# First full version of a post-norm attention + ternary SwiGLU layer: five hand-synchronised engine programs on an eight-slot software pipeline over 16 sequences

A Trainium2 kernel in raw Bass, reviewed for correctness before it was run.

## The reference

~~~python
import numpy as np
import jax
import jax.numpy as jnp
def _softmax(x, axis=-1):
    return jax.nn.softmax(x, axis=axis)
def _gelu(x):
    return jax.nn.gelu(x, approximate=True)
def _silu(x):
    return jax.nn.silu(x)
def _sigmoid(x):
    return jax.nn.sigmoid(x)
def _layernorm(x, axis=-1, eps=1e-05):
    m = jnp.mean(x, axis=axis, keepdims=True)
    v = jnp.var(x, axis=axis, keepdims=True)
    return (x - m) / jnp.sqrt(v + eps)
def _scatter_add(tgt, idx, src, axis=0):
    return tgt.at[idx].add(src)
def _segment_sum(src, seg, n):
    return jax.ops.segment_sum(src, seg, n)
kernel_name = 'mk_seq_postln_d1_jaxref_r8_ff2d49'
def setup_inputs(seed: int=0):
    np.random.seed(seed)
    _w = jnp.asarray
    def _L0_attn_setup():
        import jax, jax.numpy as jnp
        import numpy as np
        B, S, D = (2, 256, 256)
        H, G = (16, 4)
        HD = D // H
        KV = HD * G
        key = jax.random.key(seed)
        ks = jax.random.split(key, 5)
        scale = 1.0 / np.sqrt(D)
        return {'x': jax.random.normal(ks[0], (B, S, D), dtype=jnp.float32), 'Wqkv': jax.random.normal(ks[1], (D, D + 2 * KV), dtype=jnp.float32) * scale, 'bqkv': jax.random.normal(ks[2], (D + 2 * KV,), dtype=jnp.float32) * 0.01, 'Wout': jax.random.normal(ks[3], (D, D), dtype=jnp.float32) * scale, 'bout': jax.random.normal(ks[4], (D,), dtype=jnp.float32) * 0.01}
    _L0_attn_in = _L0_attn_setup()
    def _L0_ffn_setup():
        import jax, jax.numpy as jnp
        import numpy as np
        GROUP_SIZE = 64
        def ternary_quant(w_fp32, g=GROUP_SIZE):
            w = w_fp32.astype(jnp.bfloat16)
            w_g = w.reshape(-1, g)
            scale = jnp.clip(jnp.mean(jnp.abs(w_g), axis=-1, keepdims=True), 1e-08, None)
            q = jnp.clip(jnp.round(w_g / scale), -1, 1)
            w_hat = (q * scale).reshape(w.shape)
            return w + jax.lax.stop_gradient(w_hat - w)
        def rms_norm(x):
            eps = jnp.finfo(x.dtype).eps.astype(jnp.float32)
            xf = x.astype(jnp.float32)
            inv = jax.lax.rsqrt(jnp.mean(xf * xf, axis=-1, keepdims=True) + eps)
            return (xf * inv).astype(x.dtype)
        key = jax.random.key(seed)
        k1, k2, k3 = jax.random.split(key, 3)
        B, S, D = (2, 256, 256)
        H = 4 * D
        x = jax.random.normal(k1, (B, S, D), dtype=jnp.float32).astype(jnp.bfloat16)
        w_gate_up = jax.random.normal(k2, (2 * H, D), dtype=jnp.float32) * 0.02
        w_proj = jax.random.normal(k3, (D, H), dtype=jnp.float32) * 0.02
        return {'x': x, 'w_gate_up': w_gate_up, 'w_proj': w_proj}
    _L0_ffn_in = _L0_ffn_setup()
    _d = {'L0_attn_x': _L0_attn_in['x'], 'L0_attn_Wqkv': _L0_attn_in['Wqkv'], 'L0_attn_bqkv': _L0_attn_in['bqkv'], 'L0_attn_Wout': _L0_attn_in['Wout'], 'L0_attn_bout': _L0_attn_in['bout'], 'L0_ffn_w_gate_up': _L0_ffn_in['w_gate_up'], 'L0_ffn_w_proj': _L0_ffn_in['w_proj']}
    _x0 = _d['L0_attn_x']
    _d['L0_attn_x'] = jax.random.normal(jax.random.fold_in(jax.random.key(seed), 1), (16, 256, 256), dtype=_x0.dtype)
    del _x0
    return _d
def reference(L0_attn_x, L0_attn_Wqkv, L0_attn_bqkv, L0_attn_Wout, L0_attn_bout, L0_ffn_w_gate_up, L0_ffn_w_proj):
    def _L0_attn_ref(x, Wqkv, bqkv, Wout, bout):
        import jax, jax.numpy as jnp
        import numpy as np
        B, S, D = (2, 256, 256)
        H, G = (16, 4)
        HD = D // H
        KV = HD * G
        b, s, _ = x.shape
        qkv = x @ Wqkv + bqkv
        q, k, v = jnp.split(qkv, [D, D + KV], axis=-1)
        q = q.reshape(b, s, H, HD)
        k = jnp.tile(k.reshape(b, s, G, HD), (1, 1, H // G, 1))
        v = jnp.tile(v.reshape(b, s, G, HD), (1, 1, H // G, 1))
        scores = jnp.einsum('bqhd,bkhd->bhqk', q, k) / HD
        prob = jax.nn.softmax(scores, axis=-1)
        out = jnp.einsum('bhqk,bkhd->bqhd', prob, v).reshape(b, s, D)
        return out @ Wout + bout
    def _L0_ffn_ref(x, w_gate_up, w_proj):
        import jax, jax.numpy as jnp
        import numpy as np
        GROUP_SIZE = 64
        def ternary_quant(w_fp32, g=GROUP_SIZE):
            w = w_fp32.astype(jnp.bfloat16)
            w_g = w.reshape(-1, g)
            scale = jnp.clip(jnp.mean(jnp.abs(w_g), axis=-1, keepdims=True), 1e-08, None)
            q = jnp.clip(jnp.round(w_g / scale), -1, 1)
            w_hat = (q * scale).reshape(w.shape)
            return w + jax.lax.stop_gradient(w_hat - w)
        def rms_norm(x):
            eps = jnp.finfo(x.dtype).eps.astype(jnp.float32)
            xf = x.astype(jnp.float32)
            inv = jax.lax.rsqrt(jnp.mean(xf * xf, axis=-1, keepdims=True) + eps)
            return (xf * inv).astype(x.dtype)
        wq_gu = ternary_quant(w_gate_up)
        gu = jnp.einsum('bsd,hd->bsh', x, wq_gu)
        gate, up = jnp.split(gu, 2, axis=-1)
        h = jax.nn.silu(gate) * up
        hn = rms_norm(h)
        wq_p = ternary_quant(w_proj)
        return jnp.einsum('bsh,dh->bsd', hn, wq_p)
    x = L0_attn_x
    x = _layernorm(x + _L0_attn_ref(x, L0_attn_Wqkv, L0_attn_bqkv, L0_attn_Wout, L0_attn_bout), axis=-1)
    x = _layernorm(x + _L0_ffn_ref(x, L0_ffn_w_gate_up, L0_ffn_w_proj), axis=-1)
    return x
_drawn_inputs = setup_inputs
def setup_inputs(seed=0):
    import zlib
    import numpy as np
    out = dict(_drawn_inputs(seed))
    spreads = {}
    factors = {'L0_attn_bqkv': 5.485, 'L0_attn_bout': 5.462}
    for name, (base, spread) in spreads.items():
        noise = np.random.default_rng([zlib.crc32(name.encode()), seed]).standard_normal(out[name].shape)
        drawn = base * np.exp(spread * noise) if base else spread * noise
        out[name] = jnp.asarray(drawn.astype(out[name].dtype))
    for name, factor in factors.items():
        out[name] = (out[name] * factor).astype(out[name].dtype)
    return out
~~~

## The kernel

A first version; none has passed the check yet.

The kernel runs the whole layer with the five engine programs software-pipelined at eight slots per sequence. The steady state is a hardware loop of two sequences per trip, between an unrolled head and tail. Values are split into float32r high and low parts so that fast matmuls keep near-fp32 accuracy. The softmax shift enters the score matmul as two extra contraction rows, and the denominators come from ones appended to V. Ternary weights are quantised and transposed once, at the start.

~~~python
from contextlib import ExitStack
import concourse.bass as bass
from concourse import mybir
ALU = mybir.AluOpType
ACT = mybir.ActivationFunctionType
AX = mybir.AxisListType
F32 = mybir.dt.float32
F32R = mybir.dt.float32r
BF16 = mybir.dt.bfloat16
P = 128
B, S, D = 16, 256, 256
H, G, HD = 16, 4, 16
KV = G * HD
F = 4 * D
TT = S // P
DT = D // P
FT = F // P
Q_GROUP = 64
LN_EPS = 1e-5
RMS_EPS = 2.0 ** -23
SLOTS = 8
LOAD_X, X_T, PROJ_Q, PROJ_K, SAVE_QK, STACK_QK, MAX0, PROJ_V = 0, 1, 2, 2, 3, 4, 6, 8
SHIFT_T = (11, 15)
EXP0 = 13
PV0 = EXP0 + 1
PV_COPY = (PV0 + 3, PV0 + 7)
PV_T = (20, 22)
LOAD_RES, ADD_BOUT, ATT_T, PROJ_O, LN1_APPLY, X1_T = 23, 24, 24, 25, 26, 27
FFN0 = 28
DOWN0 = FFN0 + 1
SUM_SQ, LN2_STATS, LN2_APPLY = 37, 38, 39
Y_COPY = DOWN0 + 7
STORE = 39
LAST = SLOTS * B + STORE
LOOP_FROM, BODY = 48, 2 * SLOTS
LOOPS = (SLOTS * B - LOOP_FROM) // BODY
def first_head(c):
    return 8 * (c // 4) + c % 4
def quadrant(g, i):
    return 2 * (g % 2) + i
class Step:
    def __init__(self, b, s, it):
        self.b, self.s, self.it = b, s, it
        self.par = b % 2
    def count(self, per, extra):
        v = per * self.b + extra
        return v if self.it is None else self.it * (2 * per) + v
    def count2(self, per, extra):
        v = per * (self.b // 2) + extra
        return v if self.it is None else self.it * per + v
    def seq(self):
        return self.b if self.it is None else self.it * 2 + self.b
class Slot:
    def __init__(self, t, it=None):
        self.t, self.it = t, it
    def once(self, offset):
        if (self.t - offset) % SLOTS:
            return None
        return self.chunk(offset)
    def chunk(self, offset):
        b, s = divmod(self.t - offset, SLOTS)
        if self.it is None and not 0 <= b < B:
            return None
        return Step(b, s, self.it)
def wait(eng, sem, value):
    if isinstance(value, int):
        if value > 0:
            eng.wait_ge(sem, value)
    else:
        eng.wait_ge(sem, value)
def run_slots(eng, slot):
    for t in range(LOOP_FROM):
        slot(Slot(t))
    with eng.Fori(0, LOOPS) as it:
        for t in range(BODY):
            slot(Slot(LOOP_FROM + t, it))
    for t in range(LOOP_FROM + BODY * LOOPS, LAST):
        slot(Slot(t))
def previous_use(slot, position, uses):
    for back in range(slot.t + 1):
        earlier = Slot(slot.t - back, slot.it)
        for use in sorted(uses, key=lambda u: -u[1]):
            st = earlier.once(use[0])
            if st and (back or use[1] < position):
                return st, use
    return None
def postln_layer(nc, x, Wqkv, bqkv, Wout, bout, w_gate_up, w_proj, out):
    ctx = ExitStack()
    with ctx:
        def sb(name, shape, dt=F32):
            return ctx.enter_context(nc.sbuf_tensor(name, shape, dt))
        def ps(name, shape, dt=F32):
            return ctx.enter_context(nc.psum_tensor(name, shape, dt))
        def sem(name):
            return ctx.enter_context(nc.semaphore(name))
        NGU = 2 * F // P
        wgu_raw = sb("wgu_raw", [P, NGU, D])
        wp_raw = sb("wp_raw", [P, DT, F])
        NG = (NGU * D + DT * F) // Q_GROUP
        CG = F // Q_GROUP
        w_bf = sb("w_bf", [P, 2, CG, Q_GROUP], BF16)
        w_abs = sb("w_abs", [P, 2, CG, Q_GROUP], BF16)
        w_sign = sb("w_sign", [P, 2, CG, Q_GROUP], BF16)
        w_hat = sb("w_hat", [P, NG, Q_GROUP], BF16)
        w_sum = sb("w_sum", [P, NG])
        w_scale = sb("w_scale", [P, NG], BF16)
        w_half = sb("w_half", [P, NG], BF16)
        wguT = sb("wguT", [P, DT, 2 * F], F32R)
        wpT = sb("wpT", [P, FT, D], F32R)
        wqkv = sb("wqkv", [P, DT, D + 2 * KV])
        wqkv_p = [sb(f"wqkv_{n}", [P, DT, D + 2 * KV], F32R) for n in ("hi", "lo")]
        wo = sb("wo", [P, DT, D])
        wo_p = [sb(f"wo_{n}", [P, DT, D], F32R) for n in ("hi", "lo")]
        bq = sb("bq", [P, DT])
        bq_s = sb("bq_s", [P, DT])
        bk = sb("bk", [KV, 1])
        bv = sb("bv", [P, KV])
        bo = sb("bo", [P, D])
        ident = sb("ident", [P, P])
        ident_bf = sb("ident_bf", [P, P], BF16)
        ones = sb("ones", [P, 1])
        minus_half = sb("minus_half", [P, TT])
        ln_eps = sb("ln_eps", [P, TT])
        xn = sb("xn", [P, 2, TT, D])
        xT = [sb(f"xT_{n}", [P, DT, S], F32R) for n in ("hi", "lo")]
        q_f = sb("q_f", [P, DT, S])
        q_p = sb("q_p", [P, 2, DT, S], F32R)
        k_f = sb("k_f", [KV, S])
        k_p = sb("k_p", [KV, 2, S], F32R)
        q_dram = nc.dram_tensor("q_dram", [2, 2, D, S], F32)
        k_dram = nc.dram_tensor("k_dram", [2, 2, KV, S], F32)
        SROWS = 4 * HD
        XROWS = SROWS + 2
        q_st = sb("q_st", [XROWS, 2, H, S], F32R)
        k_st = sb("k_st", [XROWS, 2, G, S], F32R)
        v_ones = sb("v_ones", [P, 2, TT, G, 2 * HD])
        row_max = sb("row_max", [P, 2, H * TT])
        shift_p = [[sb(f"shift{h}_{n}", [H * TT // 2, P], F32R) for n in ("hi", "lo")] for h in range(2)]
        probs = sb("probs", [P, 2, TT, 2, S])
        pv_sb = sb("pv_sb", [P, 2, S])
        den_r = sb("den_r", [P, 2 * TT * 4])
        att = sb("att", [P, TT, D])
        attT = [sb(f"attT_{n}", [P, DT, S], F32R) for n in ("hi", "lo")]
        res = sb("res", [P, 2, TT, D])
        r1 = sb("r1", [P, TT, D])
        st1 = sb("st1", [P, TT, 6])
        mv1 = sb("mv1", [P, TT, 2])
        ve1 = sb("ve1", [P, TT])
        rstd1 = sb("rstd1", [P, TT])
        x1 = sb("x1", [P, 2, TT, D])
        x1T = [sb(f"x1T_{n}", [P, 2, DT, S], F32R) for n in ("hi", "lo")]
        tanh = sb("tanh", [P, 2, S])
        gated = sb("gated", [P, 2, S])
        h_f = sb("h_f", [P, 2, S])
        h_p = [sb(f"h_{n}", [P, 2, S], F32R) for n in ("hi", "lo")]
        h_sq = sb("h_sq", [P, 2, S])
        sq_sum = sb("sq_sum", [P, 2, S])
        y_sb = sb("y_sb", [P, TT, D])
        ms = sb("ms", [P, TT])
        inv = sb("inv", [P, TT])
        r2 = sb("r2", [P, TT, D])
        st2 = sb("st2", [P, TT, 6])
        mv2 = sb("mv2", [P, TT, 2])
        ve2 = sb("ve2", [P, TT])
        rstd2 = sb("rstd2", [P, TT])
        y_out = sb("y_out", [P, 2, TT, D])
        max_ps = ps("max_ps", [P, 2 * TT, S])
        exp_ps = ps("exp_ps", [P, TT, 2 * S])
        ffn_ps = ps("ffn_ps", [P, 2, S])
        down_ps = ps("down_ps", [P, TT, D])
        pv_ps = ps("pv_ps", [P, 2, S])
        misc_ps = ps("misc_ps", [P, 512])
        w_loaded = [sem(f"w_loaded{i}") for i in range(3)]
        consts_made, k_ones = sem("consts_made"), sem("k_ones")
        w_act, w_red, w_dve, w_tr, w_ev = sem("w_act"), sem("w_red"), sem("w_dve"), sem("w_tr"), sem("w_ev")
        w_split_hi, w_split = sem("w_split_hi"), sem("w_split")
        x_loaded = [sem(f"x_loaded{i}") for i in range(2)]
        res_loaded = [sem(f"res_loaded{i}") for i in range(2)]
        xT_made, xT_hi, xT_lo = sem("xT_made"), sem("xT_hi"), sem("xT_lo")
        q_made, q_copied, q_lo = sem("q_made"), sem("q_copied"), sem("q_lo")
        k_made, k_copied, k_lo = sem("k_made"), sem("k_copied"), sem("k_lo")
        v_made, v_copied = sem("v_made"), sem("v_copied")
        qk_saved = [sem(f"qk_saved{i}") for i in range(2)]
        qk_stacked = [sem(f"qk_stacked{i}") for i in range(2)]
        max_scored, max_taken = sem("max_scored"), sem("max_taken")
        shift_turned, shift_split = sem("shift_turned"), sem("shift_split")
        shift_hi = sem("shift_hi")
        shift_loaded = [sem(f"shift_loaded{i}") for i in range(2)]
        exp_scored, exp_done = sem("exp_scored"), sem("exp_done")
        pv_done, pv_copied, pv_turned = sem("pv_done"), sem("pv_copied"), sem("pv_turned")
        den_done, att_done = sem("den_done"), sem("att_done")
        att_turned, attT_hi, attT_lo = sem("att_turned"), sem("attT_hi"), sem("attT_lo")
        bout_added, o_made = sem("bout_added"), sem("o_made")
        r1_done, bn1_done, var1_done, ve1_done, rstd1_done, x1_done = (
            sem("r1_done"), sem("bn1_done"), sem("var1_done"), sem("ve1_done"), sem("rstd1_done"), sem("x1_done"))
        x1_turned, x1T_hi, x1T_lo = sem("x1_turned"), sem("x1T_hi"), sem("x1T_lo")
        ffn_made, tanh_done, gated_done, h_done = sem("ffn_made"), sem("tanh_done"), sem("gated_done"), sem("h_done")
        h_hi, h_squared, h_lo, h_summed = sem("h_hi"), sem("h_squared"), sem("h_lo"), sem("h_summed")
        down_done, y_copied, sq_summed, ms_done, inv_done = (
            sem("down_done"), sem("y_copied"), sem("sq_summed"), sem("ms_done"), sem("inv_done"))
        r2_done, bn2_done, var2_done, ve2_done, rstd2_done, y_done = (
            sem("r2_done"), sem("bn2_done"), sem("var2_done"), sem("ve2_done"), sem("rstd2_done"), sem("y_done"))
        waited, sp_waited = sem("waited"), sem("sp_waited")
        stored = [sem(f"stored{i}") for i in range(2)]
        GPT = D // Q_GROUP
        chunks = [(wgu_raw[:, 4 * c:4 * c + 4, :], 4 * c * GPT, 4 * GPT) for c in range(NGU // 4)]
        chunks += [(wp_raw[:, c:c + 1, :], (NGU * D + c * F) // Q_GROUP, F // Q_GROUP) for c in range(DT)]
        NCH = len(chunks)
        turns = []
        for r in range(NGU):
            if r % 2 == 0:
                turns.append((r // 4, [(w_hat, ((r + a) * D + k * P), ("gu", k, (r + a) * P)) for k in range(DT) for a in range(2)],
                              wguT[:, :, r * P:(r + 2) * P]))
        for k in range(0, FT, 2):
            turns.append((NCH - 1, [(w_hat, NGU * D + r * F + (k + a) * P, None) for a in range(2) for r in range(DT)],
                          wpT[:, k:k + 2, :]))
        block = ctx.enter_context(nc.Block())
        @block.sync
        def _(sp):
            sp.dma_start(xn[:, 0], x[0].rearrange("(t p) d -> p t d", p=P)).then_inc(x_loaded[0], 16)
            sp.dma_start(wqkv[:], Wqkv.rearrange("(t p) n -> p t n", p=P)).then_inc(w_loaded[0], 16)
            for g in range(G):
                for i in range(2):
                    at, row = 64 * (g // 2) + HD * quadrant(g, i), HD * (g + 4 * i)
                    sp.dma_start(wo[at:at + HD], Wout.rearrange("(h r) n -> r h n", h=2)[row:row + HD]
                                 ).then_inc(w_loaded[0], 16)
            with nc.allow_non_contiguous_dma("bias columns"):
                sp.dma_start(bq[:], bqkv[0:D].rearrange("(t p) -> p t", p=P)).then_inc(w_loaded[0], 16)
                sp.dma_start(bk[:], bqkv[D:D + KV].rearrange("(p o) -> p o", o=1)).then_inc(w_loaded[0], 16)
            sp.dma_start(bv[:], bqkv[D + KV:D + 2 * KV].partition_broadcast(P)).then_inc(w_loaded[0], 16)
            sp.dma_start(bo[:], bout.partition_broadcast(P)).then_inc(w_loaded[0], 16)
            sp.dma_start(wgu_raw[:], w_gate_up.rearrange("(t p) d -> p t d", p=P)).then_inc(w_loaded[1], 16)
            sp.dma_start(wp_raw[:], w_proj.rearrange("(t p) d -> p t d", p=P)).then_inc(w_loaded[2], 16)
            def sp_wait(semaphore, value):
                wait(sp, semaphore, value)
                if not isinstance(value, int):
                    sp.sem_inc(sp_waited, 1)
            def slot(n):
                for half in range(2):
                    if st := n.once(SHIFT_T[half]):
                        sp_wait(shift_split, st.count(2, half + 1))
                        for part in range(2):
                            sp.dma_start(
                                q_st[SROWS + part:SROWS + part + 1, st.par, half * H // 2:(half + 1) * H // 2, :]
                                .bitcast(F32), shift_p[half][part][:].bitcast(F32)).then_inc(shift_loaded[half], 16)
                if st := n.once(SAVE_QK):
                    sp_wait(q_lo, st.count(1, 1))
                    sp_wait(k_lo, st.count(1, 1))
                    sp_wait(qk_stacked[st.par], st.count2(128, 0))
                    sp.dma_start(q_dram[st.par].rearrange("a (m p) t -> p a m t", p=P), q_p[:].bitcast(F32)
                                 ).then_inc(qk_saved[st.par], 16)
                    sp.dma_start(k_dram[st.par].rearrange("a p t -> p a t"), k_p[:].bitcast(F32)
                                 ).then_inc(qk_saved[st.par], 16)
                if st := n.once(STACK_QK):
                    sp_wait(qk_saved[st.par], st.count2(32, 32))
                    sp_wait(exp_scored, st.count(8, -8))
                    for c in range(4):
                        sp.dma_start(
                            k_st[c * HD:(c + 1) * HD, st.par].bitcast(F32),
                            k_dram[st.par, c % 2].rearrange("(g d) t -> d g t", d=HD)).then_inc(qk_stacked[st.par], 16)
                        sp.dma_start(
                            q_st[c * HD:(c + 1) * HD, st.par].bitcast(F32),
                            q_dram[st.par, c // 2].rearrange("(h d) t -> d h t", d=HD)
                        ).then_inc(qk_stacked[st.par], 16)
                if (st := n.once(LOAD_X)) and not (st.it is None and st.b == 0):
                    sp_wait(xT_made, st.count(1, -1))
                    sp.dma_start(xn[:, st.par], x[st.seq()].rearrange("(t p) d -> p t d", p=P)
                                 ).then_inc(x_loaded[st.par], 16)
                if st := n.once(LOAD_RES):
                    sp_wait(r1_done, st.count(1, -1))
                    sp.dma_start(res[:, st.par], x[st.seq()].rearrange("(t p) d -> p t d", p=P)
                                 ).then_inc(res_loaded[st.par], 16)
                if st := n.once(STORE):
                    sp_wait(y_done, st.count(TT, TT))
                    sp.dma_start(out[st.seq()].rearrange("(t p) d -> p t d", p=P), y_out[:, st.par]
                                 ).then_inc(stored[st.par], 16)
            run_slots(sp, slot)
            for i in range(2):
                sp.wait_ge(stored[i], 16 * B // 2)
        @block.tensor
        def _(pe):
            def products(dst, lhs, rhs, start=True, stop=True):
                pairs = list(zip(lhs, rhs))
                for i, (a, b) in enumerate(pairs):
                    last = pe.matmul(dst, a, b, start=start and i == 0, stop=stop and i == len(pairs) - 1)
                return last
            pe.wait_ge(consts_made, 3)
            for n, (chunk, blocks, _) in enumerate(turns):
                pe.wait_ge(w_dve, 5 * (chunk + 1))
                if n:
                    pe.wait_ge(w_ev, n)
                for i, (w, at, _) in enumerate(blocks):
                    flat = w[:].rearrange("p g e -> p (g e)")
                    last = pe.transpose(misc_ps[:].bitcast(BF16)[:, i * P:(i + 1) * P], flat[:, at:at + P], ident_bf[:])
                last.then_inc(w_tr, 1)
            pe.wait_ge(w_ev, len(turns))
            pe.wait_ge(w_split, 2)
            pe.wait_ge(k_ones, 1)
            misc_users = [
                (PROJ_V, 0, v_copied, 1, 1), (ATT_T, 1, attT_lo, 1, 1), (X_T, 0, xT_lo, 1, 1), (PROJ_O, 1, r1_done, 1, 1),
                (PROJ_Q, 0, q_copied, 1, 1), (PROJ_K, 1, k_copied, 1, 1), (SHIFT_T[0], 0, shift_split, 2, 1),
                (X1_T, 1, x1T_lo, 1, 1), (PV_T[0], 0, att_done, 4, 2), (SUM_SQ, 0, ms_done, 1, 1),
                (PV_T[1], 0, att_done, 4, 4), (SHIFT_T[1], 0, shift_split, 2, 2)]
            def use_misc(n, pos):
                if found := previous_use(n, pos, misc_users):
                    st, (_, _, released, per, extra) = found
                    wait(pe, released, st.count(per, extra))
            def max_scores(st):
                wait(pe, qk_stacked[st.par], st.count2(128, 128))
                wait(pe, max_taken, st.count(8, st.s))
                for i in range(2):
                    head = first_head(st.s) + 4 * i
                    for t in range(TT):
                        last = pe.matmul(max_ps[:, 2 * i + t, :], q_st[0:SROWS, st.par, head, t * P:(t + 1) * P],
                                         k_st[0:SROWS, st.par, st.s % 4, :], start=True, stop=True)
                last.then_inc(max_scored, 1)
            def exp_scores(st):
                wait(pe, shift_loaded[st.s // 4], st.count(32, 32))
                wait(pe, exp_done, st.count(8, st.s))
                for t in range(TT):
                    last = pe.matmul(exp_ps[:, t, :], k_st[:, st.par, st.s % 4, t * P:(t + 1) * P],
                                     q_st[:, st.par, first_head(st.s):first_head(st.s) + 5:4, :], start=True, stop=True)
                last.then_inc(exp_scored, 1)
            def gate_up(st):
                wait(pe, x1T_lo, st.count(1, 1))
                wait(pe, h_done, st.count(8, st.s))
                for half in range(2):
                    c = half * F + st.s * P
                    last = products(ffn_ps[:, half, :],
                                    [wguT[:, k, c:c + P] for k in range(DT) for _ in range(2)],
                                    [x1T[a][:, st.par, k, :] for k in range(DT) for a in range(2)])
                last.then_inc(ffn_made, 1)
            def down(st):
                wait(pe, h_lo, st.count(8, st.s + 1))
                wait(pe, h_hi, st.count(8, st.s + 1))
                if st.s == 0:
                    wait(pe, y_copied, st.count(1, 0))
                for t in range(TT):
                    for a in range(2):
                        last = pe.matmul(down_ps[:, t, :], h_p[a][:, st.s % 2, t * P:(t + 1) * P], wpT[:, st.s, :],
                                         start=(st.s == 0 and t == 0 and a == 0), stop=(st.s == FT - 1 and a == 1),
                                         skip_group_check=True)
                last.then_inc(down_done, 1)
            def times_v(st):
                wait(pe, exp_done, st.count(8, st.s + 1))
                wait(pe, v_copied, st.count(1, 1))
                if st.s % 4 == 0:
                    wait(pe, pv_copied, st.count(2, st.s // 4))
                g = st.s % 4
                for t in range(TT):
                    for i in range(2):
                        r = 32 * quadrant(g, i)
                        last = pe.matmul(pv_ps[r:r + 32, g // 2, :], v_ones[:, st.par, t, g, :],
                                         probs[:, st.s % 2, t, i, :], start=(t == 0), stop=(t == TT - 1),
                                         tile_position=(0, r))
                last.then_inc(pv_done, 1)
            def turn(src, done):
                for i, blk in enumerate(src):
                    last = pe.transpose(misc_ps[:, i * P:(i + 1) * P], blk, ident[:])
                last.then_inc(done, 1)
            def slot(n):
                if st := n.chunk(MAX0):
                    max_scores(st)
                if st := n.chunk(EXP0):
                    exp_scores(st)
                if st := n.chunk(FFN0):
                    gate_up(st)
                if st := n.once(PROJ_V):
                    use_misc(n, 0)
                    wait(pe, xT_lo, st.count(1, 1))
                    for t in range(TT):
                        last = products(misc_ps[:, t * KV:(t + 1) * KV],
                                        [xT[a][:, k, t * P:(t + 1) * P] for k in range(DT) for a in range(2) for _ in range(2)],
                                        [wqkv_p[c][:, k, D + KV:D + 2 * KV] for k in range(DT) for _ in range(2) for c in range(2)])
                    last.then_inc(v_made, 1)
                if st := n.once(X_T):
                    use_misc(n, 0)
                    wait(pe, x_loaded[st.par], st.count2(16, 16))
                    turn([xn[:, st.par, t, k * P:(k + 1) * P] for k in range(DT) for t in range(TT)], xT_made)
                if st := n.once(PROJ_Q):
                    use_misc(n, 0)
                    wait(pe, xT_lo, st.count(1, 1))
                    for m in range(DT):
                        last = products(misc_ps[:, m * S:(m + 1) * S],
                                        [wqkv_p[c][:, k, m * P:(m + 1) * P] for k in range(DT) for c in range(2) for _ in range(2)],
                                        [xT[a][:, k, :] for k in range(DT) for _ in range(2) for a in range(2)])
                    last.then_inc(q_made, 1)
                for half in range(2):
                    if st := n.once(SHIFT_T[half]):
                        use_misc(n, 0)
                        wait(pe, max_taken, st.count(8, 4 * half + 4))
                        pe.transpose(misc_ps[0:H * TT // 2, 0:P], row_max[:, st.par, half * H:(half + 1) * H], ident[:]
                                     ).then_inc(shift_turned, 1)
                    if st := n.once(PV_T[half]):
                        use_misc(n, 0)
                        wait(pe, pv_copied, st.count(2, half + 1))
                        turn([pv_sb[:, g, t * P:(t + 1) * P] for g in range(2) for t in range(TT)], pv_turned)
                if st := n.once(SUM_SQ):
                    use_misc(n, 0)
                    wait(pe, h_summed, st.count(FT - 1, FT - 1))
                    for t in range(TT):
                        last = pe.matmul(misc_ps[:, t:t + 1], sq_sum[:, st.par, t * P:(t + 1) * P], ones[:],
                                         start=True, stop=True)
                    last.then_inc(sq_summed, 1)
                if st := n.chunk(PV0):
                    times_v(st)
                if st := n.once(ATT_T):
                    use_misc(n, 1)
                    wait(pe, att_done, st.count(4, 4))
                    turn([att[:, t, m * P:(m + 1) * P] for m in range(DT) for t in range(TT)], att_turned)
                if st := n.once(PROJ_O):
                    use_misc(n, 1)
                    wait(pe, attT_lo, st.count(1, 1))
                    for t in range(TT):
                        last = products(misc_ps[:, t * D:(t + 1) * D],
                                        [attT[a][:, m, t * P:(t + 1) * P] for m in range(DT) for a in range(2) for _ in range(2)],
                                        [wo_p[c][:, m, :] for m in range(DT) for _ in range(2) for c in range(2)])
                    last.then_inc(o_made, 1)
                if st := n.once(PROJ_K):
                    use_misc(n, 1)
                    last = products(misc_ps[0:KV, 0:S],
                                    [wqkv_p[c][:, k, D:D + KV] for k in range(DT) for c in range(2) for _ in range(2)],
                                    [xT[a][:, k, :] for k in range(DT) for _ in range(2) for a in range(2)])
                    last.then_inc(k_made, 1)
                if st := n.once(X1_T):
                    use_misc(n, 1)
                    wait(pe, x1_done, st.count(TT, TT))
                    turn([x1[:, st.par, t, k * P:(k + 1) * P] for k in range(DT) for t in range(TT)], x1_turned)
                if st := n.chunk(DOWN0):
                    down(st)
            run_slots(pe, slot)
        @block.scalar
        def _(act):
            for c, (raw, g0, ng) in enumerate(chunks):
                act.wait_ge(w_loaded[1 if c < NCH - DT else 2], 16)
                if c >= 2:
                    act.wait_ge(w_dve, 5 * (c - 1))
                flat = w_bf[:, c % 2].rearrange("p g e -> p (g e)")
                act.activation(flat, raw.rearrange("p a b -> p (a b)"), ACT.Identity).then_inc(w_act, 1)
                act.wait_ge(w_act, 3 * c + 1)
                act.activation(w_abs[:, c % 2].rearrange("p g e -> p (g e)"), flat, ACT.Abs).then_inc(w_act, 1)
                act.activation(w_sign[:, c % 2].rearrange("p g e -> p (g e)"), flat, ACT.Sign).then_inc(w_act, 1)
            act.wait_ge(w_loaded[0], 16 * 13)
            act.activation(wqkv_p[0][:], wqkv[:], ACT.Identity).then_inc(w_split_hi, 1)
            act.activation(wo_p[0][:], wo[:], ACT.Identity).then_inc(w_split_hi, 1)
            act.activation(bq_s[:], bq[:], ACT.Identity, scale=1.0 / HD).then_inc(w_split_hi, 1)
            act.wait_ge(w_split_hi, 3)
            def high(dst, src):
                return act.activation(dst, src, ACT.Identity)
            def slot(n):
                if st := n.chunk(EXP0):
                    wait(act, exp_scored, st.count(8, st.s + 1))
                    wait(act, pv_done, st.count(8, st.s - 1))
                    act.activation(probs[:, st.s % 2], exp_ps[:], ACT.Exp).then_inc(exp_done, 1)
                if st := n.chunk(FFN0):
                    wait(act, ffn_made, st.count(8, st.s + 1))
                    wait(act, gated_done, st.count(8, st.s - 1))
                    act.activation(tanh[:, st.s % 2, :], ffn_ps[:, 0, :], ACT.Tanh, scale=0.5).then_inc(tanh_done, 1)
                if st := n.once(X_T):
                    wait(act, xT_made, st.count(1, 1))
                    wait(act, v_made, st.count(1, 0))
                    high(xT[0][:], misc_ps[:].rearrange("p (k t) -> p k t", k=DT)).then_inc(xT_hi, 1)
                if st := n.once(PROJ_Q):
                    wait(act, q_made, st.count(1, 1))
                    wait(act, q_lo, st.count(1, 0))
                    if st.it is not None or st.b > 0:
                        wait(act, qk_saved[1 - st.par], Step(st.b - 1, 0, st.it).count2(32, 32))
                    for m in range(DT):
                        for dst in (q_f[:, m, :], q_p[:, 0, m, :]):
                            last = act.activation(dst, misc_ps[:, m * S:(m + 1) * S], ACT.Identity,
                                                  bias=bq_s[:, m:m + 1], scale=1.0 / HD)
                    last.then_inc(q_copied, 1)
                if st := n.once(X1_T):
                    wait(act, x1_turned, st.count(1, 1))
                    wait(act, ffn_made, st.count(8, -8))
                    high(x1T[0][:, st.par], misc_ps[:].rearrange("p (k t) -> p k t", k=DT)).then_inc(x1T_hi, 1)
                if st := n.once(ATT_T):
                    wait(act, att_turned, st.count(1, 1))
                    wait(act, o_made, st.count(1, 0))
                    high(attT[0][:], misc_ps[:].rearrange("p (k t) -> p k t", k=DT)).then_inc(attT_hi, 1)
                if st := n.once(PROJ_K):
                    wait(act, k_made, st.count(1, 1))
                    wait(act, k_lo, st.count(1, 0))
                    for dst in (k_f[:], k_p[:, 0, :]):
                        last = act.activation(dst, misc_ps[0:KV, 0:S], ACT.Identity, bias=bk[:, 0:1])
                    last.then_inc(k_copied, 1)
                if st := n.chunk(FFN0):
                    wait(act, h_done, st.count(8, st.s + 1))
                    wait(act, down_done, st.count(8, st.s - 1))
                    high(h_p[0][:, st.s % 2, :], h_f[:, st.s % 2, :]).then_inc(h_hi, 1)
                    if st.s == 0:
                        wait(act, sq_summed, st.count(1, -1))
                        dst = sq_sum[:, st.par, :]
                    else:
                        wait(act, h_summed, st.count(FT - 1, max(st.s - 2, 0)))
                        dst = h_sq[:, st.s % 2, :]
                    act.activation(dst, h_f[:, st.s % 2, :], ACT.Square).then_inc(h_squared, 1)
                for half in range(2):
                    if st := n.once(PV_COPY[half]):
                        wait(act, pv_done, st.count(8, 4 * half + 4))
                        wait(act, pv_turned, st.count(2, half))
                        act.activation(pv_sb[:], pv_ps[:], ACT.Identity).then_inc(pv_copied, 1)
                if st := n.once(Y_COPY):
                    wait(act, down_done, st.count(8, 8))
                    wait(act, r2_done, st.count(TT, 0))
                    act.activation(y_sb[:], down_ps[:], ACT.Identity).then_inc(y_copied, 1)
            run_slots(act, slot)
        @block.vector
        def _(dve):
            dve.memset(k_st[SROWS:XROWS].bitcast(F32), 1.0).then_inc(k_ones, 1)
            nd = 0
            for c, (_, g0, ng) in enumerate(chunks):
                gs = slice(g0, g0 + ng)
                dve.wait_ge(w_act, 3 * c + 3)
                dve.tensor_reduce(w_sum[:, gs], w_abs[:, c % 2], AX.X, ALU.add).then_inc(w_red, 1)
                dve.wait_ge(w_red, 3 * c + 1)
                dve.tensor_scalar(w_scale[:, gs], w_sum[:, gs], 1.0 / Q_GROUP, 1e-8, ALU.mult, ALU.max).then_inc(w_red, 1)
                dve.wait_ge(w_red, 3 * c + 2)
                dve.tensor_scalar(w_half[:, gs], w_scale[:, gs], 0.5, None, ALU.mult).then_inc(w_red, 1)
                dve.wait_ge(w_red, 3 * c + 3)
                half = w_half[:, gs].unsqueeze(2).broadcast_to([P, ng, Q_GROUP])
                scale = w_scale[:, gs].unsqueeze(2).broadcast_to([P, ng, Q_GROUP])
                hat = w_hat[:, gs, :]
                for a, b, op in ((w_abs[:, c % 2], half, ALU.is_gt), (hat, scale, ALU.mult), (hat, w_sign[:, c % 2], ALU.mult),
                                 (hat, w_bf[:, c % 2], ALU.subtract), (hat, w_bf[:, c % 2], ALU.add)):
                    if nd:
                        dve.wait_ge(w_dve, nd)
                    dve.tensor_tensor(hat, a, b, op).then_inc(w_dve, 1)
                    nd += 1
            for n, (_, blocks, dst) in enumerate(turns):
                dve.wait_ge(w_tr, n + 1)
                dve.tensor_copy(dst, misc_ps[:].bitcast(BF16)[:, 0:4 * P].rearrange("p (k t) -> p k t", k=2)
                                ).then_inc(w_ev, 1)
            dve.wait_ge(w_split_hi, 2)
            dve.tensor_tensor(wqkv_p[1][:], wqkv[:], wqkv_p[0][:].bitcast(F32), ALU.subtract).then_inc(w_split, 1)
            dve.tensor_tensor(wo_p[1][:], wo[:], wo_p[0][:].bitcast(F32), ALU.subtract).then_inc(w_split, 1)
            def low(dst, src, hi):
                return dve.tensor_tensor(dst, src, hi.bitcast(F32), ALU.subtract)
            def misc2():
                return misc_ps[:].rearrange("p (k t) -> p k t", k=2)
            def slot(n):
                if st := n.once(LN2_STATS):
                    wait(dve, inv_done, st.count(1, 1))
                    wait(dve, y_copied, st.count(1, 1))
                    for t in range(TT):
                        dve.scalar_tensor_tensor(r2[:, t, :], y_sb[:, t, :], inv[:, t:t + 1], x1[:, st.par, t, :],
                                                 ALU.mult, ALU.add).then_inc(r2_done, 1)
                    for t in range(TT):
                        wait(dve, r2_done, st.count(TT, t + 1))
                        dve.bn_stats(st2[:, t, :], r2[:, t, :]).then_inc(bn2_done, 1)
                    wait(dve, bn2_done, st.count(TT, TT))
                    dve.sem_inc(waited, 1)
                    for t in range(TT):
                        dve.bn_aggr(mv2[:, t, :], st2[:, t, :]).then_inc(var2_done, 1)
                if st := n.once(LN2_APPLY):
                    wait(dve, rstd2_done, st.count(1, 1))
                    wait(dve, stored[st.par], st.count2(16, 0))
                    for t in range(TT):
                        dve.tensor_scalar(y_out[:, st.par, t, :], r2[:, t, :], mv2[:, t, 0:1], rstd2[:, t:t + 1],
                                          ALU.subtract, ALU.mult).then_inc(y_done, 1)
                if st := n.once(LN1_APPLY):
                    wait(dve, rstd1_done, st.count(1, 1))
                    for t in range(TT):
                        dve.tensor_scalar(x1[:, st.par, t, :], r1[:, t, :], mv1[:, t, 0:1], rstd1[:, t:t + 1],
                                          ALU.subtract, ALU.mult).then_inc(x1_done, 1)
                if st := n.chunk(MAX0):
                    wait(dve, max_scored, st.count(8, st.s + 1))
                    if st.s == 0:
                        wait(dve, shift_turned, st.count(2, -2))
                    head = first_head(st.s)
                    dve.tensor_reduce(row_max[:, st.par].rearrange("p (h t) -> p h t", t=TT)[:, head:head + 5:4, :],
                                      max_ps[:].rearrange("p (i t) k -> p i t k", i=2), AX.X, ALU.max
                                      ).then_inc(max_taken, 1)
                if st := n.chunk(FFN0):
                    wait(dve, tanh_done, st.count(8, st.s + 1))
                    dve.scalar_tensor_tensor(gated[:, st.s % 2, :], tanh[:, st.s % 2, :], 1.0, ffn_ps[:, 0, :],
                                             ALU.add, ALU.mult).then_inc(gated_done, 1)
                    wait(dve, gated_done, st.count(8, st.s + 1))
                    wait(dve, h_lo, st.count(8, st.s - 1))
                    wait(dve, h_squared, st.count(8, st.s - 1))
                    dve.tensor_tensor(h_f[:, st.s % 2, :], gated[:, st.s % 2, :], ffn_ps[:, 1, :], ALU.mult
                                      ).then_inc(h_done, 1)
                if st := n.once(PROJ_V):
                    wait(dve, v_made, st.count(1, 1))
                    wait(dve, pv_done, st.count(8, -8))
                    for t in range(TT):
                        last = dve.tensor_tensor(
                            v_ones[:, st.par, t, :, 0:HD],
                            misc_ps[:, t * KV:(t + 1) * KV].rearrange("p (g d) -> p g d", g=G),
                            bv[:].rearrange("p (g d) -> p g d", g=G), ALU.add)
                    last.then_inc(v_copied, 1)
                if st := n.once(X_T):
                    wait(dve, xT_hi, st.count(1, 1))
                    low(xT[1][:], misc2(), xT[0][:]).then_inc(xT_lo, 1)
                if st := n.once(PROJ_K):
                    wait(dve, k_copied, st.count(1, 1))
                    low(k_p[:, 1, :], k_f[:], k_p[:, 0, :]).then_inc(k_lo, 1)
                for half in range(2):
                    if st := n.once(SHIFT_T[half]):
                        src = misc_ps[0:H * TT // 2, 0:P]
                        hi, lo = shift_p[half]
                        wait(dve, shift_turned, st.count(2, half + 1))
                        wait(dve, shift_loaded[half], st.count(32, 0))
                        dve.tensor_scalar(hi[:], src, -1.0, None, ALU.mult).then_inc(shift_hi, 1)
                        wait(dve, shift_hi, st.count(2, half + 1))
                        dve.scalar_tensor_tensor(lo[:], src, -1.0, hi[:].bitcast(F32), ALU.mult, ALU.subtract
                                                 ).then_inc(shift_split, 1)
                    if st := n.once(PV_T[half]):
                        pv = misc_ps[:].rearrange("p (g t j e) -> p g t j e", g=2, t=TT, j=4)
                        rec = den_r[:].rearrange("p (g t j) -> p g t j", g=2, t=TT)
                        wait(dve, pv_turned, st.count(2, half + 1))
                        wait(dve, att_done, st.count(4, 2 * half))
                        dve.reciprocal(rec.rearrange("p g t j -> p (g t) j"),
                                       pv.rearrange("p g t j e -> p (g t) j e")[:, :, :, HD]).then_inc(den_done, 1)
                        wait(dve, den_done, st.count(2, half + 1))
                        if half == 0:
                            wait(dve, att_turned, st.count(1, 0))
                        for i in range(2):
                            last = dve.tensor_tensor(
                                att[:].rearrange("p t (h i j d) -> p t h i j d", h=2, i=2, j=4)[:, :, half, i],
                                pv[:, i, :, :, 0:HD],
                                rec[:, i].unsqueeze(3).broadcast_to([P, TT, 4, HD]), ALU.mult).then_inc(att_done, 1)
                        last
                if st := n.once(SUM_SQ):
                    wait(dve, sq_summed, st.count(1, 1))
                    dve.tensor_scalar(ms[:], misc_ps[:, 0:TT], 1.0 / F, 4.0 * RMS_EPS, ALU.mult, ALU.add
                                      ).then_inc(ms_done, 1)
                if st := n.once(ATT_T):
                    wait(dve, attT_hi, st.count(1, 1))
                    low(attT[1][:], misc2(), attT[0][:]).then_inc(attT_lo, 1)
                if st := n.once(PROJ_O):
                    wait(dve, o_made, st.count(1, 1))
                    wait(dve, bout_added, st.count(1, 1))
                    dve.tensor_tensor(r1[:], misc2(), res[:, st.par], ALU.add).then_inc(r1_done, 1)
                    wait(dve, r1_done, st.count(1, 1))
                    for t in range(TT):
                        dve.bn_stats(st1[:, t, :], r1[:, t, :]).then_inc(bn1_done, 1)
                    wait(dve, bn1_done, st.count(TT, TT))
                    dve.sem_inc(waited, 1)
                    for t in range(TT):
                        dve.bn_aggr(mv1[:, t, :], st1[:, t, :]).then_inc(var1_done, 1)
                if st := n.once(X1_T):
                    wait(dve, x1T_hi, st.count(1, 1))
                    low(x1T[1][:, st.par], misc2(), x1T[0][:, st.par]).then_inc(x1T_lo, 1)
            run_slots(dve, slot)
        @block.gpsimd
        def _(pool):
            pool.memset(ident[:], 0.0).then_inc(consts_made, 1)
            pool.memset(ones[:], 1.0)
            pool.memset(minus_half[:], -0.5)
            pool.memset(ln_eps[:], LN_EPS)
            pool.memset(v_ones[:], 1.0)
            pool.wait_ge(consts_made, 1)
            pool.affine_select(out=ident[:], in_=ident[:], compare_op=ALU.not_equal, fill=1.0, base=0,
                               pattern=[[-1, P]], channel_multiplier=1).then_inc(consts_made, 1)
            pool.wait_ge(consts_made, 2)
            pool.tensor_copy(ident_bf[:], ident[:]).then_inc(consts_made, 1)
            def rsqrt(dst, src, done):
                pool.tensor_tensor(dst, src, minus_half[:], ALU.pow).then_inc(done, 1)
            def slot(n):
                if st := n.chunk(FFN0):
                    wait(pool, h_hi, st.count(8, st.s + 1))
                    wait(pool, down_done, st.count(8, st.s - 1))
                    pool.tensor_tensor(h_p[1][:, st.s % 2, :], h_f[:, st.s % 2, :],
                                       h_p[0][:, st.s % 2, :].bitcast(F32), ALU.subtract).then_inc(h_lo, 1)
                    if st.s:
                        wait(pool, h_squared, st.count(8, st.s + 1))
                        wait(pool, h_summed, st.count(FT - 1, st.s - 1))
                        pool.tensor_tensor(sq_sum[:, st.par, :], sq_sum[:, st.par, :], h_sq[:, st.s % 2, :], ALU.add
                                           ).then_inc(h_summed, 1)
                if st := n.once(PROJ_Q):
                    wait(pool, q_copied, st.count(1, 1))
                    pool.tensor_tensor(q_p[:, 1], q_f[:], q_p[:, 0].bitcast(F32), ALU.subtract).then_inc(q_lo, 1)
                if st := n.once(ADD_BOUT):
                    wait(pool, res_loaded[st.par], st.count2(16, 16))
                    for t in range(TT):
                        last = pool.tensor_tensor(res[:, st.par, t, :], res[:, st.par, t, :], bo[:], ALU.add)
                    last.then_inc(bout_added, 1)
                if st := n.once(PROJ_O):
                    wait(pool, var1_done, st.count(TT, TT))
                    pool.tensor_tensor(ve1[:], mv1[:, :, 1], ln_eps[:], ALU.add).then_inc(ve1_done, 1)
                    wait(pool, ve1_done, st.count(1, 1))
                    rsqrt(rstd1[:], ve1[:], rstd1_done)
                if st := n.once(SUM_SQ):
                    wait(pool, ms_done, st.count(1, 1))
                    rsqrt(inv[:], ms[:], inv_done)
                if st := n.once(LN2_STATS):
                    wait(pool, var2_done, st.count(TT, TT))
                    pool.tensor_tensor(ve2[:], mv2[:, :, 1], ln_eps[:], ALU.add).then_inc(ve2_done, 1)
                    wait(pool, ve2_done, st.count(1, 1))
                    rsqrt(rstd2[:], ve2[:], rstd2_done)
            run_slots(pool, slot)
_INS = ["L0_attn_x", "L0_attn_Wqkv", "L0_attn_bqkv", "L0_attn_Wout", "L0_attn_bout", "L0_ffn_w_gate_up",
        "L0_ffn_w_proj"]
def kernel(**inputs):
    import numpy as _np
    import concourse.bacc as _bacc
    from concourse import mybir as _mybir
    from concourse.bass_utils import run_bass_kernel_spmd as _run
    nc = _bacc.Bacc("TRN2", target_bir_lowering=False, num_devices=1)
    arrays, args = {}, []
    for name in _INS:
        a = _np.ascontiguousarray(inputs[name])
        arrays[f"in_{name}_dram"] = a
        args.append(nc.dram_tensor(f"in_{name}_dram", a.shape, _mybir.dt.from_np(a.dtype), kind="ExternalInput").ap())
    out = nc.dram_tensor("out_0_dram", (B, S, D), _mybir.dt.float32, kind="ExternalOutput").ap()
    postln_layer(nc, *args, out)
    r = _run(nc, [arrays], core_ids=[0])
    return r.results[0]["out_0_dram"]
~~~

## The check

The check is the build for the chip, then a run in the instruction-level simulator with its race detector on. The run must end, and the outputs must be finite and agree with the reference within bounds. The ways it can end:

A. it passes
B. a data race: two accesses to the same memory (SBUF, PSUM or DRAM) that nothing orders, a PSUM bank conflict among them
C. a semaphore race: a wait that different increments can meet, or an increment or clear that is not ordered with a wait and can change what the wait sees
D. deadlock or hang: instructions wait on each other for ever, whether the build finds the cycle, the simulator stops, or the run times out
E. NaN or inf turns up in an output or on the way
F. wrong values: finite, but they differ from the reference by more than the check allows
G. a read of memory that was never written or still holds another tile's data, or an access out of bounds
H. the build refuses the kernel: no space, an operand or instruction that the hardware rules do not allow, or a check of the builder such as low-precision accumulation
I. the chip stops the program with an error

## The review, before the run

**Loop bookkeeping.** `LOOP_FROM` is 48 and `LOOPS` is 5, so the loop covers slots 48 to 127 and the tail begins at 128. In the loop the smallest sequence index is 2 (offset 39 at t=55) and the largest is 7+2·4=15. `count` advances by 2·per a trip and `count2` by per, which suits per-parity semaphores. The last store is at 8·15+39=159, below `LAST`=167.

**misc_ps (one bank, twelve users).** Modulo eight, the users are PROJ_V/ATT_T, X_T/PROJ_O, PROJ_Q/PROJ_K, SHIFT0/X1_T, PV_T0, SUM_SQ, PV_T1 and SHIFT1. No position is taken twice. `previous_use` finds the user just before, and each release is the last reader's semaphore (`att_done` at 4b+2 and 4b+4, `shift_split` at 2b+1 and 2b+2). Where ACT and DVE both read the bank, the `_hi` semaphore separates them.

**Other PSUM.** The tensors take 2+2+1+1+1+1 = 8 banks. `max_ps`, `exp_ps` and `ffn_ps` are rewritten only after `max_taken`, `exp_done` and `h_done`. `down_ps` starts once per sequence; the second half finds its bits clear and overwrites, as the Trainium skill's PSUM page describes. The two open groups in `times_v` lie in different quadrants.

**Double buffers.**
- `probs`: `pv_done` ≥ 8b+s−1 covers chunk s−2.
- `h_f`: `h_lo` and `h_squared` ≥ 8b+s−1.
- `h_p`: `down_done` ≥ 8b+s−1.
- `h_sq`: 7b+max(s−2,0) is right because chunk 0 goes to `sq_sum`.
- `q_st`/`k_st`: `exp_scored` ≥ 8b−8 closes sequence b−2, and covers the later shift rows because SP runs in order.
- `q_p`/`k_p`: ACT waits for both saves of b−1 (32) before PROJ_Q, and PROJ_K follows it.
- `xn`, `res`, `x1T`, `y_out`, `row_max`: each waits for the consumer of b−2.

**Same-engine hazards.** DVE read-after-write pairs wait on semaphores such as `r1_done`, `bn1_done`, `gated_done`, `den_done`, `shift_hi` and `w_dve`. Pool waits on `ve1_done` and `h_summed`. `r2` and `mv2` are rewritten behind the wait for `inv_done`, which Pool raises after a `ms_done` increment that DVE issued after their read.

**DMA semaphores.** `w_loaded[0]` counts 13 transfers and is waited at 16·13. Every shared semaphore is waited at its full sum: 32 for saves and shifts, 128 for stacks. A later batch cannot be issued before the earlier one has landed. `bo` and `bv` have no direct wait, but Pool and DVE inherit one through ACT.

**Deadlock.** SP at slot t needs other engines up to slot t; they need SP only up to t−1. Within a slot, PE issues max, exp and gate/up before the misc users, and down last. No cycle appears.

**Layout.** Chunk s holds heads 8·(s//4)+s%4 and four above, both in group s%4, matching `jnp.tile`. The `att` column 128·half+64·(g//2)+16·quadrant matches the permuted `wo` rows, which fill all 128 partitions. The four stacked row blocks give hi·hi, hi·lo, lo·hi and lo·lo.

**Numerics.** The bf16 test |w| > scale/2 equals rounding the quotient, even at mantissas 255 to 256. The factor 2 in `gated` is absorbed by `4.0 * RMS_EPS`. Subtract-then-add of `w_bf` repeats the reference's bf16 rounding.

**Uninitialised reads.** `v_ones` and the `k_st` ones rows are set in full; every PSUM region read is written first.

**Space.** The SBUF tensors total 212,248 bytes per partition, about 212,608 when padded to 32 bytes. The Trainium skill's SBUF page leaves about 208 KiB, 212,992 bytes. It fits by a few hundred bytes.

**Least trusted.** Two operand pairs agree in element count but not in shape. The shift DMA sends `[16,128]` into `[1,8,256]`; row order (h, t, p) flattens correctly. The Exp activation writes `[P,2,2,256]` from `[P,2,512]`. Refusal by the builder, there or over the SBUF margin, is the main remaining risk.

Chances: A 60%, B 9%, C 3%, D 4%, E 2%, F 6%, G 2%, H 13%, I 1%.

Forecast: A

## The result

The version passed the check.

## Why

The one result shown is the pass. No earlier try and no run with a part left out is printed. What each line contributes is therefore read from the code, and every slip below is not run.

**Shared bank.** Twelve users take turns in `misc_ps`. PE's `use_misc` calls `previous_use`, which steps back slot by slot to the last user, and then waits on that user's release. Modulo eight the users are PROJ_V/ATT_T at 0, X_T/PROJ_O at 1, PROJ_Q/PROJ_K at 2, SHIFT_T[0]/X1_T at 3, PV_T[0] at 4, SUM_SQ at 5, PV_T[1] at 6 and SHIFT_T[1] at 7. Paired users have different positions, and PE issues position 0 first. `(PV_T[0], 0, att_done, 4, 2)` asks for 4b+2, both products of half 0. An extra of 1 would let SUM_SQ overwrite the bank while DVE still reads it.

**Same-slot waits.** At residue 2, PROJ_K waits for `q_copied` of the same slot, and ACT reaches that copy only after its Exp and Tanh. PE issues `exp_scores` and `gate_up` earlier in the slot, so ACT can get there. With both projections placed ahead of `exp_scores`, PE would wait for `q_copied`, while ACT waited at Exp for an `exp_scored` that PE had not issued. That would be a deadlock once attention chunks are active.

**One start for a bank.** `down_ps` is one bank and holds two accumulations. `start=(st.s == 0 and t == 0 and a == 0)` clears the written bits once. The t = 1 columns then find their bits clear, overwrite, and accumulate afterwards. A start on each t would clear t = 0's bits, so its next matmul would overwrite the partial sum. PE waits on `y_copied` ≥ b before the next sequence starts.

**Interleaved groups.** `times_v` keeps two groups open, but `r = 32 * quadrant(g, i)` puts them in different quadrants. When g = 2 returns to the quadrants of g = 0, that earlier group is complete, so clearing bits costs nothing. `wait(pe, pv_copied, st.count(2, st.s // 4))` protects the bank until ACT has copied each half.

**Stacked Q and K.** SP waits `exp_scored` ≥ 8b−8 before it refills the parity buffer. That is the end of sequence b−2, and its last exp chunk is at slot 8b+4, the slot of STACK_QK. The later shift rows follow on the same engine. The DRAM round trip waits for the full 32 on `qk_saved`. The eight refill DMAs total 128, which is what `max_scores` waits for.

**Alternating buffers.** `pv_done` ≥ 8b+s−1 means chunk s−2 has left `probs[s % 2]`. With s−2 in place of s−1, this wait would cover only chunk s−3. The buffer would then rest on PE's order, in which `times_v` of chunk s−2 is issued before the `exp_scores` of chunk s that Exp also waits for.

**Numerics.** `(tanh + 1) * gate` is twice SiLU, so h is doubled and its mean square is four times larger. `4.0 * RMS_EPS` makes the inverse root exactly half, and the factor cancels. Chunk s covers heads `8*(s//4)+s%4` and four above, all in group s%4. The permuted `wo` load matches the column order of `att`.

**Not settled.** The pass gives no margin on error bounds or SBUF space. It does not show which waits are redundant, nor what the `waited` and `sp_waited` increments contribute.

## On a chip

No run on a chip is shown, so run time and agreement there are open. The Trainium skill's PSUM page reports written bits left set after runtime start and persisting across kernels; by the code, each accumulation begins with a start, or in columns that a start in the same bank has just cleared. The skill's ScalarE page measures Exp errors up to 165 ULP on silicon, and nothing shown says whether the simulator reproduces them.

## The review in hindsight

The forecast was right. Two steps carried it. The first was the modulo-eight tally of `misc_ps` users, with releases such as `att_done` at 4b+2 and 4b+4. The second was the rule "SP at slot t needs other engines up to slot t; they need SP only up to t−1." Together they close the shared bank and the cross-engine waits through SP with numbers.

There are real gaps, though none was a fault. The PSUM paragraph covers rewrites of `max_ps`, `exp_ps` and `ffn_ps` only; it never quotes the `pv_copied` and `y_copied` waits that protect `pv_ps` and `down_ps`. Same-slot waits get one sentence, and the PROJ_Q to PROJ_K handover through ACT, where issue order matters, is not traced. Pool's memsets of `ones`, `minus_half`, `ln_eps` and `v_ones` carry no increment of their own. They rest on Pool's order before the third `consts_made`, and the review does not mention that.

The largest doubt, 13% on a build refusal, came from a tight SBUF total and two operand pairs of different shape. The build accepted both, so the arithmetic pointing to a fit held.

## What to carry to other kernels

When many users share one PSUM bank in a slot schedule, list them by slot modulo the period and by issue position, and match each entry to the semaphore count of the previous user's last reader. Where a wait names work of the same slot, walk both engines' issue order and check that nothing the holder needs first stands behind the waiter. For several accumulations in one bank, find which matmul carries the start flag: on trn2 it clears the written bits of the whole bank in each quadrant it touches, so a start must not come while another group in the same bank and quadrant is still accumulating.
